# Graph attention layer: row normalisation, projection, masked softmax and residual sum

A Trainium2 kernel in raw Bass, and a series of changes to it. Each change is traced through the code, then its result is given.

The kernel normalises the 32 tiles of `x`, turns each on TensorE through the banks in `banks_t`, splits it into fp16 high and low parts, and projects it with `w_hi` and `w_lo` into banks 6 and 7, from which ScalarE's `keep_h` fills `h_sb`. Column `F` of `h_sb` for the first eight tiles is spread over all partitions and turned by `exp_c` into the first 1,024 columns of `c_row`. VectorE combines `c_row`, `g_col` and the adjacency tiles, which arrive through a ring of `R` = 4 slots, into edge weights that are split into `p_hi` and `p_lo` and multiplied with `v_sb` into eight PSUM banks. For each of the four groups of eight row blocks, the sums are divided by their denominators, added to `x_sb`, left in `rows_sb` and stored; for the first three groups ScalarE first copies the sums to `rows_sb`. Every engine has its own instruction stream, and only counted semaphores order one engine against another.

## The inputs

The reference program's inputs, by name, type and shape:

~~~text
x: float32 [4096, 256]
adj: int32 [4096, 4096]
L0_gnn_W: float32 [256, 256]
L0_gnn_a1: float32 [256]
L0_gnn_a2: float32 [256]
~~~

## The kernel

This version passes the check below. Parts that the changes do not touch are left out, as marked.

~~~python
import concourse.bass as bass
from concourse import mybir
from contextlib import ExitStack
import math
def gat_layer(nc, x, adj, adj_t, w, w_t, a1, a2, out):
    fp32, fp16, u32 = mybir.dt.float32, mybir.dt.float16, mybir.dt.uint32
    ALU, ACT, AX = mybir.AluOpType, mybir.ActivationFunctionType, mybir.AxisListType
    P = 128
    N, F = x.shape
    T = N // P
    KC = F // P
    FW = F + 2
    FD = F + 1
    FP = F + 32
    EPS = 1e-5
    W_PARTS = (slice(0, F), slice(F, FW))
    RB = 8
    NG = T // RB
    WG = RB * P
    HALF = RB // 2
    U = 8
    Q = T // U
    R = 4
    AHEAD = 2
    LATE = 4
    CLOSING = 3
    ROWS_TOGETHER = ((0, 2), (2, 4), (4, 6), (6, 7), (7, 8))
    SOON = T - LATE
    BUSY_START, BUSY_SUMS = 1, 1
    XB = 4
    CT = 512 // P
    CW = CT * P
    PARTS = {0: ((0, 2), (2, 4), (4, 6), (6, 8)), 1: ((0, 4), (4, 8))}
    LOW_PARTS = {0: ((0, 4), (4, 8)), 1: ((0, 4), (4, 8))}
    X_CHUNKS = [(0, 2), (2, 4)] + [(a, a + XB) for a in range(XB, T, XB)]
    BATCHES = [(0, 2), (2, 4), (4, 8), (8, 12), (12, 18), (18, 24), (24, 32)]
    BATCH_OF = {t: m for m, (a, b) in enumerate(BATCHES) for t in range(a, b)}
    BY_VECTOR = [26]
    BY_SCALAR = [0, 1] + list(range(4, 14, 2)) + [15, 19, 21, 23, 24, 25, 29]
    BY_GPSIMD = [2] + list(range(3, 15, 2)) + [14, 16, 17, 18, 20, 22, 27, 28, 30, 31]
    HIGH_BY_VECTOR = []
    HIGH_BY_SCALAR = [2, 6] + list(range(14, T, 2))
    HIGH_BY_GPSIMD = [0, 4, 8, 10, 12]
    SHIFTED = [0, 2, 3, 4, 5, 6]
    KEPT_BY_VECTOR = []
    KEPT_BY_SCALAR = list(range(0, T))
    RN = 8
    RT = 8
    HN_UP = 2.0 ** 11
    W_UP = 2.0 ** 15
    P_UP = 2.0 ** 15
    H_DOWN = 2.0 ** -15
    ONE_UP = 2.0 ** 14
    DEN_LOW = 2.0 ** -6 * P_UP * ONE_UP
    DEN_TINY = 1e-30
    NEG_INF = -9e15
    SLOPE = 0.2
    GC = 4
    D_MARGIN = 1.05 * 2.0 ** 20
    H_UP = HN_UP * W_UP * H_DOWN
    NORM_TINY = 1e-36
    ctx = ExitStack()
    with ctx:
        def sb(name, shape, dt=fp32):
            return ctx.enter_context(nc.sbuf_tensor(name, shape, dt))
        def sem(name):
            return ctx.enter_context(nc.semaphore(name))
# ... lines 68 to 105 left out
        d_most = sb("d_most", [P, 1])
        d_up = sb("d_up", [P, 1])
        d_top = sb("d_top", [P, 1])
        d_early = sb("d_early", [P, 1])
        d_safe = sb("d_safe", [P, 1])
        gp_args = sb("gp_args", [P, 2, T])
# ... lines 112 to 117 left out
        warm = sb("warm", [P, 1])
        den = sb("den", [P, T])
        inv_den = sb("inv_den", [P, T])
        c_turned = sb("c_turned", [T, P])
        den_least = sb("den_least", [P, 1])
        den_low = sb("den_low", [P, 1])
        den_is_low = sb("den_is_low", [P, 1])
        plain_needed = sb("plain_needed", [1, 1], mybir.dt.int32)
        unit = sb("unit", [P, 1])
        s_col = sb("s_col", [P, T])
        d_col = sb("d_col", [P, T])
        row_max = sb("row_max", [P, 2])
        row_sum = sb("row_sum", [P, 1])
        row_inv = sb("row_inv", [P, 2])
        c_flat = nc.dram_tensor("c_flat", [T, P], fp32, kind="Internal").ap()
        ps = ctx.enter_context(nc.psum_tensor("ps", [P, 8, 512], fp32))
        bank_w, bank_n, bank_d, bank_s = 4, 1, 0, 4
        bank_h = 6
        banks_t = (2, 3, 1)
        TB = len(banks_t)
        LAST_IN_BANK_D_TURNED = max(t for t in range(T) if t % TB == TB - 1)
        a_rows_turned = ps[:, bank_h + 1, 0:2 * KC]
        a_turned = a_rows_turned.rearrange("p (n c) -> p n c", c=KC)
        a_cols = ident_a[:].rearrange("p (c n) -> p c n", n=2)[:, 0:P // 2 + 2:P // 2 + 1, :]
        wa_in_psum = ps[:, bank_w:bank_w + KC, P:P + 2]
        w_in_psum = ps[:, bank_w:bank_w + KC, 0:2 * (P + 2)].rearrange("p c (o n) -> p c o n", o=KC)[:, :, :, 0:P]
        def in_halves(kept_w):
            return kept_w[:, :, 0:F].rearrange("p c (o n) -> p c o n", o=KC)
        x_loaded = [sem(f"x_loaded{m}") for m in range(len(X_CHUNKS))]
        a_loaded = sem("a_loaded")
        a_all_turned = sem("a_all_turned")
        a_kept = sem("a_kept")
        norm_tiny_ready = sem("norm_tiny_ready")
        wa_scale_ready = sem("wa_scale_ready")
        pool_step = sem("pool_step")
        scales_ready = sem("scales_ready")
# ... lines 154 to 177 left out
        hnt_hi_ready = sem("hnt_hi_ready")
        hnt_lo_ready = sem("hnt_lo_ready")
        h_done = sem("h_done")
        h_kept = sem("h_kept")
        d_part_ready = sem("d_part_ready")
        d_turned = sem("d_turned")
        c_bias_ready = sem("c_bias_ready")
        g_args_ready = sem("g_args_ready")
        gp_args_ready = sem("gp_args_ready")
        w2_ready = sem("w2_ready")
        part_lo_ready = [sem(f"part_lo_ready{t}") for t in PARTS]
        v_hi_vector = sem("v_hi_vector")
        v_hi_scalar = sem("v_hi_scalar")
        v_hi_gpsimd = sem("v_hi_gpsimd")
        h_kept_vector = sem("h_kept_vector")
        d_most_ready = sem("d_most_ready")
        d_all_spread = sem("d_all_spread")
        d_top_ready = sem("d_top_ready")
        d_early_ready = sem("d_early_ready")
        d_safe_ready = sem("d_safe_ready")
        c_exp_ready = sem("c_exp_ready")
        c_col_ready = sem("c_col_ready")
        s_spread = sem("s_spread")
        gp_ready = sem("gp_ready")
        v_lo_ready = sem("v_lo_ready")
        v_ones_ready = sem("v_ones_ready")
        weights_ready = sem("weights_ready")
        p_hi_ready = sem("p_hi_ready")
        p_lo_ready = sem("p_lo_ready")
        slot_free = sem("slot_free")
        rows_done = sem("rows_done")
        rows_kept = sem("rows_kept")
        den_ready = sem("den_ready")
        inv_den_ready = sem("inv_den_ready")
        out_ready = sem("out_ready")
        last_stored = sem("last_stored")
        rows_free = sem("rows_free")
        c_blocks_ready = sem("c_blocks_ready")
        c_flat_stored = sem("c_flat_stored")
        c_row_loaded = sem("c_row_loaded")
        out_stored = [sem(f"out_stored{k}") for k in range(RB)]
        low_ready = sem("low_ready")
        low_counted = sem("low_counted")
# ... lines 221 to 245 left out
        def turned(part, t):
            ring = hnt_hi if part == "hi" else hnt_lo
            return ring[:, :, t % RT * P:(t % RT + 1) * P]
        def parts_of(table, t, m):
            k0, k1 = table[t][m]
            return slice(k0 * P, k1 * P), m == len(table[t]) - 1, m + 1
        def high_part_of(t):
            for tiles_of, ready in ((HIGH_BY_VECTOR, v_hi_vector), (HIGH_BY_SCALAR, v_hi_scalar),
                                    (HIGH_BY_GPSIMD, v_hi_gpsimd)):
                if t in tiles_of:
                    return ready, tiles_of.index(t) + 1
        def kept(t):
            for tiles_of, ready in ((KEPT_BY_VECTOR, h_kept_vector), (KEPT_BY_SCALAR, h_kept)):
                if t in tiles_of:
                    return ready, tiles_of.index(t) + 1
        def all_kept(engine):
            engine.wait_ge(h_kept, len(KEPT_BY_SCALAR))
            if KEPT_BY_VECTOR:
                engine.wait_ge(h_kept_vector, len(KEPT_BY_VECTOR))
        def in_chunks(bank):
            return ps[:, bank, 0:F].rearrange("p (c n) -> p c n", c=KC)
        block = ctx.enter_context(nc.Block())
        @block.sync
        def _(sp):
            sp.dma_start(w_nat[:], w_v).then_inc(w_nat_loaded, 16)
            for m, (t0, t1) in enumerate(X_CHUNKS):
                sp.dma_start(x_sb[:, t0:t1, :], x_v[:, t0:t1, :]).then_inc(x_loaded[m], 16)
            def load_edges(u, t, g):
                sp.dma_start(adj_sb[:, u % R, :], edges[bass.ds(t * P, P), bass.ds(g * WG, WG)])\
                  .then_inc(adj_loaded[u % R], 16)
            def load_tiles(g, q, first):
                for u in range(U):
                    if u >= R or not first:
                        sp.wait_ge(weights_ready, g * T + q * U + (u - R + 1))
                    load_edges(u, q * U + u, g)
            load_tiles(0, 0, True)
            def load_c(g):
                sp.dma_start(c_row[:, g * WG:(g + 1) * WG],
                             c_flat.rearrange("t p -> (t p)")[g * WG:(g + 1) * WG].partition_broadcast(P))\
                  .then_inc(c_row_loaded, 16)
            load_tiles(0, 1, False)
            sp.wait_ge(c_flat_stored, 16 * (P // T))
            for g in range(1, NG):
                load_c(g)
                if 1 + g < Q:
                    load_tiles(0, 1 + g, False)
            with sp.Fori(1, NG) as g:
                with sp.Fori(0, Q) as q:
                    load_tiles(g, q, False)
            for k in range(RB):
                sp.wait_ge(out_ready, (NG - 1) * RB + k + 1)
                sp.dma_start(out_v[:, (NG - 1) * RB + k, :], rows_sb[:, k, 0:F]).then_inc(last_stored, 16)
            sp.wait_ge(plain_known, 1)
            needed = sp.value_load(plain_needed[0:1, 0:1], min_val=0, max_val=1)
            with sp.If(needed > 0):
                sp.wait_ge(last_stored, 16 * RB)
                sp.sem_inc(stores_complete, 1)
                sp.wait_ge(d_row_kept, 1)
                sp.dma_start(c_flat, c_turned[:]).then_inc(d_flat_stored, 16)
                sp.wait_ge(d_flat_stored, 16)
                sp.dma_start(d_row[:], c_flat.rearrange("t p -> (t p)").partition_broadcast(P)).then_inc(d_row_loaded, 16)
                with sp.Fori(0, T) as b:
                    sp.dma_start(adj_rows, adj.bitcast(u32)[bass.ds(b * P, P), :]).then_inc(adj_rows_loaded, 16)
                    sp.wait_ge(block_out_ready, b + 1)
                    sp.dma_start(out_v[:, bass.ds(b, 1), :], rows_sb[:, 0:1, 0:F]).then_inc(block_stored, 16)
                    sp.wait_ge(block_stored, b * 16 + 16)
                    sp.sem_inc(blocks_finished, 1)
            sp.wait_ge(last_stored, 16 * RB)
        @block.gpsimd
        def _(pool):
# ... lines 316 to 323 left out
            def normalise(t):
                pool.wait_ge(rstd_ready, BATCH_OF[t] + 1)
                if t >= RN:
                    pool.wait_ge(hn_turned, t - RN + 1)
                nc.gpsimd.tensor_scalar(hn_sb[:, t % RN, :], x_sb[:, t, :], moments[:, t, 0:1], rstd[:, t:t + 1],
                                        ALU.subtract, ALU.mult).then_inc(hn_gpsimd_ready, 1)
            def value_hi(t):
                pool.wait_ge(*kept(t + 1))
                nc.gpsimd.tensor_copy(v_sb[:, t:t + 2, 0, 0:F], h_sb[:, t:t + 2, 0:F]).then_inc(v_hi_gpsimd, 1)
            pool.wait_ge(norms_ready, 1)
            nc.gpsimd.tensor_scalar(wa_norm[:], norms[:, 0:1], norms[:, 1:2], W_UP ** 2, ALU.mult, ALU.mult)\
# ... lines 335 to 348 left out
            pool.wait_ge(wa_hi_ready, 1)
            nc.gpsimd.tensor_copy(w2_hi[:], w_hi[:, :, F + 1:FW].to_broadcast([P, KC, P])).then_inc(w2_ready, 1)
            normalise(9)
            normalise(11)
# ... lines 353 to 371 left out
            with pool.Fori(0, NG - 1) as g:
                for k in range(RB):
                    pool.wait_ge(out_ready, g * RB + (k + 1))
                    pool.dma_start(out_v[:, bass.ds(g * RB + k, 1), :], rows_sb[:, k:k + 1, 0:F])\
                        .then_inc(out_stored[k], 16)
# ... lines 377 to 380 left out
        def _(act):
            def std_of(m):
                t0, t1 = BATCHES[m]
                act.wait_ge(moments_ready, t1)
                nc.scalar.activation(std[:, t0:t1], moments[:, t0:t1, 1], ACT.Sqrt,
                                     bias=eps_sb[:, 0:1], scale=HN_UP ** -2).then_inc(std_ready, 1)
            def keep_h(t):
                act.wait_ge(h_done, t + 1)
                nc.scalar.activation(h_sb[:, t, :], ps[:, bank_h + t % 2, 0:FW], ACT.Copy, scale=H_DOWN)\
                    .then_inc(h_kept, 1)
            def normalise(t):
                act.wait_ge(shift_ready, SHIFTED.index(BATCH_OF[t]) + 1)
                if t >= RN:
                    act.wait_ge(hn_turned, t - RN + 1)
                nc.scalar.activation(hn_sb[:, t % RN, :], x_sb[:, t, :], ACT.Identity, bias=shift[:, t:t + 1],
                                     scale=rstd[:, t:t + 1]).then_inc(hn_scalar_ready, 1)
            for n, a in enumerate((a1, a2)):
                act.dma_start(a_rows[n * KC:(n + 1) * KC, :], a.rearrange("(c p) -> c p", p=P)).then_inc(a_loaded, 16)
            def split_hn_hi(t):
                act.wait_ge(hn_turned, t + 1)
                if t >= RT:
                    act.wait_ge(h_done, t - RT + 1)
                nc.scalar.activation(turned("hi", t), in_chunks(banks_t[t % TB]), ACT.Relu).then_inc(hnt_hi_ready, 1)
            def value_hi(t):
                act.wait_ge(*kept(t + 1))
                nc.scalar.activation(v_sb[:, t:t + 2, 0, 0:F], h_sb[:, t:t + 2, 0:F], ACT.Copy).then_inc(v_hi_scalar, 1)
            def exp_c(m):
                k0, k1 = PARTS[0][m]
                bank, column = bank_s + k0 // CT, k0 % CT * P
                act.wait_ge(c_bias_ready, 1)
                act.wait_ge(s_spread, k0 // CT + 1)
                nc.scalar.activation(c_row[:, k0 * P:k1 * P], ps[:, bank, column:column + (k1 - k0) * P], ACT.Exp,
                                     bias=exp_bias[:, 0:1], scale=exp_scale[:, 0:1]).then_inc(c_exp_ready, 1)
            def hi_part(t, m):
                part, last, count = parts_of(PARTS, t, m)
                act.wait_ge(gp_ready, 1)
                if last:
                    act.wait_ge(weights_ready, t + 1)
                else:
                    act.wait_ge(part_weights_ready[t], count)
                nc.scalar.activation(p_hi[:, t, part], p_sb[:, t, part], ACT.Copy, scale=p_scale[:, t:t + 1])\
                    .then_inc(p_hi_ready if last else part_hi_ready[t], 1)
            def exp_gp(tiles, n):
                act.wait_ge(gp_args_ready, n)
                nc.scalar.activation(gp[:, :, tiles], gp_args[:, :, tiles], ACT.Exp).then_inc(gp_ready, 1)
            def split_hi(u, t, n):
                act.wait_ge(weights_ready, n + (u + 1))
                act.wait_ge(slot_free, n + (u + 1))
                nc.scalar.activation(p_hi[:, u % R, :], p_sb[:, u % R, :], ACT.Copy, scale=p_scale[:, bass.ds(t, 1)])\
                    .then_inc(p_hi_ready, 1)
# ... lines 431 to 594 left out
            def keep_rows(g):
                for k in range(RB):
                    act.wait_ge(rows_free, g * RB + (k + 1))
                    act.wait_ge(rows_done, g * RB + (k + 1))
                    nc.scalar.activation(rows_sb[:, k, :], ps[:, k, 0:FD], ACT.Copy).then_inc(rows_kept, 1)
                act.sem_inc(slot_free, 1)
            def tiles_later(g, ahead):
                for u in range(U):
                    if u == ahead:
                        keep_rows(g - 1)
                    split_hi(u, u, g * T)
                with act.Fori(1, Q) as q:
                    for u in range(U):
                        split_hi(u, q * U + u, g * T + q * U)
# ... lines 609 to 621 left out
        def _(dve):
            steps = [0]
            def link(instruction):
                steps[0] += 1
                instruction.then_inc(dve_step, 1)
                dve.wait_ge(dve_step, steps[0])
            def stats_of(t):
                for m, (t0, _) in enumerate(X_CHUNKS):
                    if t == t0:
                        dve.wait_ge(x_loaded[m], 16)
                nc.vector.bn_stats(stats[:, t, :], x_sb[:, t, :]).then_inc(stats_ready, 1)
            def gather(t):
                dve.wait_ge(stats_ready, t + 1)
                nc.vector.bn_aggr(moments[:, t, :], stats[:, t, :]).then_inc(moments_ready, 1)
            def rstd_of(m):
                dve.wait_ge(std_ready, m + 1)
                batch = slice(*BATCHES[m])
                nc.vector.reciprocal(rstd[:, batch], std[:, batch]).then_inc(rstd_ready, 1)
            def shift_of(m):
                batch = slice(*BATCHES[m])
                dve.wait_ge(rstd_ready, m + 1)
                nc.vector.scalar_tensor_tensor(out=shift[:, batch], in0=moments[:, batch, 0], scalar=-1.0,
                                               in1=rstd[:, batch], op0=ALU.mult, op1=ALU.mult).then_inc(shift_ready, 1)
            def split_hn_lo(t):
                dve.wait_ge(hnt_hi_ready, t + 1)
                nc.vector.scalar_tensor_tensor(out=turned("lo", t), in0=in_chunks(banks_t[t % TB]), scalar=0.0,
                                               in1=turned("hi", t), op0=ALU.max, op1=ALU.subtract)\
                    .then_inc(hnt_lo_ready, 1)
            def normalise(t):
                dve.wait_ge(rstd_ready, BATCH_OF[t] + 1)
                if t >= RN:
                    dve.wait_ge(hn_turned, t - RN + 1)
                nc.vector.tensor_scalar(hn_sb[:, t % RN, :], x_sb[:, t, :], moments[:, t, 0:1], rstd[:, t:t + 1],
                                        ALU.subtract, ALU.mult).then_inc(hn_vector_ready, 1)
            def value_lo(t):
                dve.wait_ge(*high_part_of(t))
                nc.vector.tensor_tensor(v_sb[:, t:t + 2, 1, 0:F], h_sb[:, t:t + 2, 0:F], v_sb[:, t:t + 2, 0, 0:F], ALU.subtract)\
                    .then_inc(v_lo_ready, 1)
            def weights_part(t, m):
                part, last, _ = parts_of(PARTS, t, m)
                dve.wait_ge(c_exp_ready, len([e for _, e in PARTS[0] if e <= PARTS[t][m][1]]))
                if m == 0:
                    dve.wait_ge(gp_ready, 1)
                    dve.wait_ge(adj_loaded[t], 16)
                nc.vector.scalar_tensor_tensor(out=p_sb[:, t, part], in0=c_row[:, part], scalar=g_col[:, t:t + 1],
                                               in1=adj_sb[:, t, part], op0=ALU.max, op1=ALU.min)\
                    .then_inc(weights_ready if last else part_weights_ready[t], 1)
            def low_part(t, m):
                part, last, count = parts_of(LOW_PARTS, t, m)
                k1 = LOW_PARTS[t][m][1]
                if last:
                    dve.wait_ge(p_hi_ready, t + 1)
                else:
                    n = [i for i, (_, e) in enumerate(PARTS[t]) if e == k1][0]
                    dve.wait_ge(part_hi_ready[t], n + 1)
                nc.vector.scalar_tensor_tensor(out=p_lo[:, t, part], in0=p_sb[:, t, part], scalar=p_scale[:, t:t + 1],
                                               in1=p_hi[:, t, part], op0=ALU.mult, op1=ALU.subtract)\
                    .then_inc(p_lo_ready if last else part_lo_ready[t], 1)
            def edge_weights(u, t, loads, g):
                dve.wait_ge(adj_loaded[u % R], loads)
                nc.vector.scalar_tensor_tensor(out=p_sb[:, u % R, :], in0=c_row[:, bass.ds(g * WG, WG)],
                                               scalar=g_col[:, bass.ds(t, 1)], in1=adj_sb[:, u % R, :],
                                               op0=ALU.max, op1=ALU.min).then_inc(weights_ready, 1)
            def split_lo(u, t, n):
                dve.wait_ge(p_hi_ready, n + (u + 1))
                nc.vector.scalar_tensor_tensor(out=p_lo[:, u % R, :], in0=p_sb[:, u % R, :], scalar=p_scale[:, bass.ds(t, 1)],
                                               in1=p_hi[:, u % R, :], op0=ALU.mult, op1=ALU.subtract)\
                    .then_inc(p_lo_ready, 1)
# ... lines 690 to 818 left out
            split_hn_lo(27)
            split_hn_lo(28)
            value_lo(8)
            split_hn_lo(29)
            dve.wait_ge(h_kept, SOON - 1)
            nc.vector.tensor_reduce(d_most[:], h_sb[:, 0:SOON - 1, F + 1], AX.X, ALU.max).then_inc(d_most_ready, 1)
            split_hn_lo(30)
            split_hn_lo(31)
            dve.wait_ge(h_kept, SOON)
            dve.wait_ge(d_most_ready, 1)
            nc.vector.tensor_scalar(d_up[:], h_sb[:, SOON - 1, F + 1:FW], d_most[:, 0:1], 1 / H_DOWN, ALU.max, ALU.mult)\
                .then_inc(d_part_ready, 1)
            dve.wait_ge(d_all_spread, 1)
            nc.vector.tensor_reduce(d_top[:], ps[:, bank_d, 0:LATE * P], AX.X, ALU.max).then_inc(d_top_ready, 1)
            dve.wait_ge(d_turned, 1)
            nc.vector.tensor_reduce(d_early[:], ps[:, banks_t[-1], 0:P], AX.X, ALU.max).then_inc(d_early_ready, 1)
            dve.wait_ge(d_top_ready, 1)
            dve.wait_ge(d_early_ready, 1)
            nc.vector.tensor_scalar(d_safe[:], d_top[:], d_early[:, 0:1], D_MARGIN, ALU.max, ALU.add).then_inc(d_safe_ready, 1)
            dve.wait_ge(scales_ready, 5)
            dve.wait_ge(d_safe_ready, 1)
            nc.vector.tensor_scalar(exp_bias[:], d_safe[:], exp_scale[:, 2:3], None, ALU.mult).then_inc(c_bias_ready, 1)
            dve.wait_ge(c_bias_ready, 1)
            nc.vector.tensor_scalar(gp_args[:, 0, 0:R], h_sb[:, 0:R, F + 1], exp_scale[:, 1:2],
                                    exp_bias[:, 0:1], ALU.mult, ALU.add).then_inc(g_args_ready, 1)
            dve.wait_ge(g_args_ready, 1)
            nc.vector.tensor_scalar(gp_args[:, 1, 0:R], gp_args[:, 0, 0:R], 0.25, math.log(P_UP), ALU.mult, ALU.add)\
                .then_inc(gp_args_ready, 1)
            value_lo(10)
            weights_part(0, 0)
            weights_part(0, 1)
# ... lines 850 to 857 left out
            dve.wait_ge(c_bias_ready, 1)
            nc.vector.tensor_scalar(gp_args[:, 0, R:T], h_sb[:, R:T, F + 1], exp_scale[:, 1:2],
                                    exp_bias[:, 0:1], ALU.mult, ALU.add).then_inc(g_args_ready, 1)
            edge_weights(2, 2, 16, 0)
# ... lines 862 to 965 left out
            def group_den(g):
                dve.wait_ge(rows_kept, g * RB + RB)
                nc.vector.tensor_scalar(den[:, bass.ds(g * RB, RB)], rows_sb[:, :, F], den_scale[:, 0:1],
                                        DEN_TINY, ALU.mult, ALU.max).then_inc(den_ready, 1)
            def group_inverse(g):
                dve.wait_ge(den_ready, g + 1)
                nc.vector.reciprocal(inv_den[:, bass.ds(g * RB, RB)], den[:, bass.ds(g * RB, RB)])\
                    .then_inc(inv_den_ready, 1)
            def rows_out(g, k):
                b = g * RB + k
                dve.wait_ge(inv_den_ready, g + 1)
                nc.vector.scalar_tensor_tensor(out=rows_sb[:, k:k + 1, 0:F], in0=rows_sb[:, k:k + 1, 0:F],
                                               scalar=inv_den[:, bass.ds(b, 1)], in1=x_sb[:, bass.ds(b, 1), :],
                                               op0=ALU.mult, op1=ALU.add).then_inc(out_ready, 1)
            def tiles(g, q, first, rows):
                for u in range(U):
                    if rows and u == 0:
                        group_den(g - 1)
                    edge_weights(u, q * U + u, g * (32 * Q) + q * 32 + 16 * (u // R + 1), g)
                    if rows and u == 0:
                        group_inverse(g - 1)
                    if u > 0 or not first:
                        split_lo(u - 1, q * U + (u - 1), g * T + q * U)
                    if rows:
                        rows_out(g - 1, u)
# ... lines 991 to 997 left out
            for k, k1 in ROWS_TOGETHER:
# ... lines 999 to 1003 left out
                if k == 0:
                    dve.wait_ge(rows_free, (NG - 1) * RB + RB)
                for n in range(k1 - k):
                    nc.vector.scalar_tensor_tensor(out=rows_sb[:, k + n, 0:F], in0=ps[:, k + n, 0:F],
# ... lines 1008 to 1015 left out
            with dve.If(needed > 0):
                link(nc.vector.tensor_scalar(unit[:], wa_norm[:], 1.0 / H_UP, None, ALU.mult))
                nc.vector.tensor_scalar(d_col[:], h_sb[:, :, F + 1], unit[:, 0:1], None, ALU.mult).then_inc(d_col_ready, 1)
                link(nc.vector.tensor_scalar(s_col[:], h_sb[:, :, F], unit[:, 0:1], None, ALU.mult))
                dve.wait_ge(stores_complete, 1)
                dve.wait_ge(d_row_loaded, 16)
                SCORE_STEPS = 8
                with dve.Fori(0, T) as b:
                    def ordered(step, instruction):
                        instruction.then_inc(score_step, 1)
                        dve.wait_ge(score_step, b * SCORE_STEPS + (step + 1))
# ... lines 1027 to 1052 left out
        def _(pe):
            pe.sem_inc(slot_free, R)
            def keep_busy(bank, count):
                for _ in range(count):
                    nc.tensor.matmul(ps[:, bank, 0:P], ones[:], ones[:], start=True, stop=True)
# ... lines 1058 to 1063 left out
            pe.wait_ge(a_loaded, 32)
            nc.tensor.transpose(a_rows_turned, a_rows[:], ident[0:2 * KC, 0:2 * KC]).then_inc(a_all_turned, 1)
            keep_busy(bank_h, BUSY_SUMS)
            def turn_w(c, o):
                out = ps[:, bank_w + c, o * P:(o + 1) * P + 2]
                beside = ident_a[:, 0:P + 2] if o else ident_a[:, 2:P + 4]
                return nc.tensor.matmul(out, w_nat[:, o, c * P:(c + 1) * P], beside, start=False, stop=(o == KC - 1))
# ... lines 1071 to 1073 left out
            pe.wait_ge(sumsq_ready, 2)
            nc.tensor.matmul(ps[:, bank_n, 0:2], ones[:], sumsq[:], start=True, stop=True).then_inc(sumsq_summed, 1)
            turn_w(0, 1).then_inc(w_turned, 1)
            turn_w(1, 0)
            turn_w(1, 1).then_inc(w_turned, 1)
            def turn(t):
                for tiles_of, ready in ((BY_VECTOR, hn_vector_ready), (BY_SCALAR, hn_scalar_ready),
                                        (BY_GPSIMD, hn_gpsimd_ready)):
                    if t in tiles_of:
                        pe.wait_ge(ready, tiles_of.index(t) + 1)
                if t >= TB:
                    pe.wait_ge(hnt_lo_ready, t - TB + 1)
                for c in range(KC):
                    last = nc.tensor.transpose(ps[:, banks_t[t % TB], c * P:(c + 1) * P],
                                               hn_sb[:, t % RN, c * P:(c + 1) * P], ident[:])
                last.then_inc(hn_turned, 1)
            def bank_of(t):
                return ps[:, bank_h + t % 2, 0:FW]
            def project_hi(t):
                pe.wait_ge(hnt_hi_ready, t + 1)
                if t >= 2:
                    pe.wait_ge(*kept(t - 2))
                if t == 0:
                    pe.wait_ge(w_hi_ready, KC)
                    pe.wait_ge(wa_hi_ready, 1)
                for c in range(KC):
                    nc.tensor.matmul(bank_of(t), turned("hi", t)[:, c, :], w_hi[:, c, 0:FW], start=(c == 0), stop=False)
            def project_w_lo(t):
                if t == 0:
                    pe.wait_ge(w_lo_ready, KC + 1)
                for c in range(KC):
                    nc.tensor.matmul(bank_of(t), turned("hi", t)[:, c, :], w_lo[:, c, 0:FW], start=False, stop=False)
            def project_lo(t):
                pe.wait_ge(hnt_lo_ready, t + 1)
                for c in range(KC):
                    last = nc.tensor.matmul(bank_of(t), turned("lo", t)[:, c, :], w_hi[:, c, 0:FW],
                                            start=False, stop=(c == KC - 1))
                last.then_inc(h_done, 1)
            def turn_s(t):
                pe.wait_ge(*kept(t))
                last = nc.tensor.transpose(ps[:, bank_s + t // CT, t % CT * P:(t % CT + 1) * P],
                                           h_sb[:, t, F:F + 1].to_broadcast([P, P]), ident[:])
                if t % CT == CT - 1:
                    last.then_inc(s_spread, 1)
            def spread_d():
                pe.wait_ge(w2_ready, 1)
                pe.wait_ge(hnt_hi_ready, T)
                a = SOON % RT * P
                for c in range(KC):
                    last = nc.tensor.matmul(ps[:, bank_d, 0:LATE * P], w2_hi[:, c, :], hnt_hi[:, c, a:a + LATE * P],
                                            start=(c == 0), stop=(c == KC - 1))
                last.then_inc(d_all_spread, 1)
            def turn_d():
                pe.wait_ge(d_part_ready, 1)
                pe.wait_ge(hnt_lo_ready, LAST_IN_BANK_D_TURNED + 1)
                nc.tensor.transpose(ps[:, banks_t[-1], 0:P], d_up[:, 0:1].to_broadcast([P, P]), ident[:]).then_inc(d_turned, 1)
            keep_busy(bank_h, 3)
            turn(0)
            turn(1)
            project_hi(0)
            project_w_lo(0)
            project_lo(0)
            project_hi(1)
            project_w_lo(1)
            turn(2)
            turn_s(0)
            project_lo(1)
            turn(3)
            project_hi(2)
            project_w_lo(2)
            project_lo(2)
            project_hi(3)
            project_w_lo(3)
            project_lo(3)
            turn(4)
            turn_s(1)
            turn_s(2)
            turn(5)
            turn(6)
            project_hi(4)
            project_w_lo(4)
            project_lo(4)
            turn(7)
            project_hi(5)
            project_w_lo(5)
            project_lo(5)
            project_hi(6)
            project_w_lo(6)
            project_lo(6)
            turn(8)
            project_hi(7)
            project_w_lo(7)
            project_lo(7)
            turn(9)
            turn(10)
            project_hi(8)
            project_w_lo(8)
            turn_s(3)
            turn(11)
            project_lo(8)
            project_hi(9)
            project_w_lo(9)
            project_lo(9)
            project_hi(10)
            project_w_lo(10)
            project_lo(10)
            turn(12)
            turn(13)
            project_hi(11)
            project_w_lo(11)
            project_lo(11)
            turn(14)
            project_hi(12)
# ... lines 1187 to 1243 left out
            project_w_lo(26)
            project_lo(26)
            turn(30)
            turn(31)
            project_hi(27)
            project_w_lo(27)
            project_lo(27)
            spread_d()
            project_hi(28)
            project_w_lo(28)
            turn_d()
            project_lo(28)
            project_hi(29)
            project_w_lo(29)
            project_lo(29)
            turn_s(4)
            turn_s(5)
            project_hi(30)
            project_w_lo(30)
            project_lo(30)
            project_hi(31)
            project_w_lo(31)
            project_lo(31)
            turn_s(6)
            turn_s(7)
            def product(u, t, k, part, v, start, stop):
                width = F if v else FD
                return nc.tensor.matmul(ps[:, k, 0:width], part[:, u % R, k * P:(k + 1) * P],
                                        v_sb[:, bass.ds(t, 1), v, 0:width],
                                        start=start, stop=stop, skip_group_check=True)
            def sums(u, t, n, g, first):
                pe.wait_ge(p_hi_ready, n + (u + 1))
                for k in range(RB):
                    if first:
                        pe.wait_ge(rows_kept, (g - 1) * RB + (k + 1))
                    product(u, t, k, p_hi, 0, first, False)
                    product(u, t, k, p_hi, 1, False, False)
                pe.wait_ge(p_lo_ready, n + (u + 1))
                for k in range(RB):
                    done = product(u, t, k, p_lo, 0, False, False)
                done.then_inc(slot_free, 1)
            def sums_in_parts(t):
                for m, (k0, k1) in enumerate(PARTS[t]):
                    _, last, count = parts_of(PARTS, t, m)
                    if last:
                        pe.wait_ge(p_hi_ready, t + 1)
                    else:
                        pe.wait_ge(part_hi_ready[t], count)
                    for k in range(k0, k1):
                        if t == 0 and k == bank_h:
                            pe.wait_ge(*kept(T - 2))
                        if t == 0 and k == bank_h + 1:
                            pe.wait_ge(*kept(T - 1))
                        product(t, t, k, p_hi, 0, t == 0, False)
                        product(t, t, k, p_hi, 1, False, False)
# ... lines 1299 to 1307 left out
            def last_sums(t, n, closing):
                for k in range(RB):
                    for u in range(U - closing, U):
                        if k == 0:
                            pe.wait_ge(p_lo_ready, n + (u + 1))
                        product(u, t + u, k, p_hi, 0, False, False)
                        product(u, t + u, k, p_hi, 1, False, False)
                        done = product(u, t + u, k, p_lo, 0, False, u == U - 1)
                        if u < U - 1 and k == RB - 1:
                            done.then_inc(slot_free, 1)
                    done.then_inc(rows_done, 1)
            def tiles(g, q, first, last, closing=2):
                n = g * T + q * U
                for u in range(U - closing if last else U):
                    sums(u, q * U + u, n, g, first and u == 0)
                if last:
                    last_sums(q * U, n, closing)
            def group(g, closing):
                tiles(g, 0, True, False)
                with pe.Fori(1, Q - 1) as q:
                    tiles(g, q, False, False)
                tiles(g, Q - 1, False, True, closing)
            pe.wait_ge(v_ones_ready, 1)
            def first_group(q, closing):
                for u in range(U - closing):
                    pe.wait_ge(v_lo_ready, q * (U // 2) + (u // 2 + 1))
                    sums(u, q * U + u, q * U, 0, False)
# ... lines 1335 to 1348 left out
            pe.wait_ge(low_ready, 1)
            nc.tensor.matmul(ps[0:1, 0, 0:1], den_is_low[:], ones[:, 0:1], start=True, stop=True).then_inc(low_counted, 1)
            pe.wait_ge(plain_known, 1)
            needed = pe.value_load(plain_needed[0:1, 0:1], min_val=0, max_val=1)
            with pe.If(needed > 0):
                pe.wait_ge(d_col_ready, 1)
                nc.tensor.transpose(ps[0:T, 0, 0:P], d_col[:], ident[:]).then_inc(d_col_turned, 1)
                with pe.Fori(0, T) as b:
                    def turn_weights(n):
                        for c in range(GC):
                            j = (n * GC + c) * P
                            last = nc.tensor.transpose(ps[:, 1 + n % 2, c * P:(c + 1) * P], scores[:, j:j + P], ident[:])
                        last.then_inc(weights_turned, 1)
                    pe.wait_ge(exp_ready, b + 1)
                    turn_weights(0)
                    for n in range(T // GC):
# ... lines 1365 to 1367 left out
                        for c in range(GC):
                            half = 2 + 2 * (n % 2) + c // 2
                            last = nc.tensor.matmul(ps[:, 0, 0:F], rows_sb[:, half, (c % 2) * P:(c % 2 + 1) * P],
                                                    h_sb[:, n * GC + c, 0:F], start=(n + c == 0),
                                                    stop=(n * GC + c == T - 1))
                    last.then_inc(block_done, 1)
def kernel(x, adj, L0_gnn_W, L0_gnn_a1, L0_gnn_a2):
    import numpy as np
# ... lines 1376 to 1388 left out
    args = [nc.dram_tensor(name, a.shape, mybir.dt.from_np(a.dtype), kind="ExternalInput").ap()
            for name, a in arrays.items()]
    out = nc.dram_tensor("out", arrays["x"].shape, mybir.dt.float32, kind="ExternalOutput").ap()
# ... lines 1392 to 1394 left out
~~~

## The check

Each version is built for the chip and then run in the instruction-level simulator with its race detector on. The run must end, and the outputs must be finite and agree with the reference within bounds. A version can fail by a data race (a PSUM bank conflict among them), a semaphore race, a deadlock, NaN or inf, wrong values, a read of memory that it has not written, or a refusal by the build. The simulator fills memory that was never written with NaN and refuses most reads of bytes that still belong to an earlier tile.

## Change 1, to the kernel above

~~~diff
--- before.py
+++ after.py
@@ -1136,7 +1136,6 @@
             project_hi(1)
             project_w_lo(1)
             turn(2)
-            turn_s(0)
             project_lo(1)
             turn(3)
             project_hi(2)
@@ -1146,8 +1145,6 @@
             project_w_lo(3)
             project_lo(3)
             turn(4)
-            turn_s(1)
-            turn_s(2)
             turn(5)
             turn(6)
             project_hi(4)
~~~

The change removes the calls `turn_s(0)`, `turn_s(1)` and `turn_s(2)` from the PE stream and leaves the other five `turn_s` calls in place. Two things are to be checked: whether `s_spread` reaches every count that `exp_c` waits for, and whether columns `0` to `3 * P` of bank `bank_s` hold the values of tiles 0 to 2 when `exp_c` reads them.

`s_spread` is incremented by `turn_s` only `if t % CT == CT - 1`, with `CT` = 4. Those calls are `turn_s(3)` and `turn_s(7)`, and both remain. `exp_c` waits for `k0 // CT + 1`, which is 1, 1, 2, 2 over `PARTS[0]`. Two increments cover all four waits, so no engine is held here.

Bank `bank_s` is bank 4, which is also `bank_w`. `turn_w(0, 1)` writes `o * P:(o + 1) * P + 2`, columns 128 to 257, and the writes with `o` = 0 cover columns 0 to 129, so transposed W ends at column 257. `turn_s(3)` writes columns 384 to 511. Columns 258 to 383 lay in the range 256 to 383 that `turn_s(2)` wrote.

`exp_c(0)` reads columns 0 to 255, which are written but hold W and its attention columns instead of scores; that second fault gives wrong numbers without stopping the run. `exp_c(1)` has `k0` = 2 and reads columns 256 to 511, including the 126 columns left without a value. The semaphore lets this read through, and it touches unwritten PSUM before any output can be compared.

Verdict: it reads memory that it has not written, or goes out of bounds.

Result: the version read memory that it had not written, or went out of bounds.

~~~text
RuntimeError: Attempt to read data for psum tensor ps (id: 1) accessed memory that's partially uninitialized
~~~

## Change 2, to the kernel above

~~~diff
--- before.py
+++ after.py
@@ -28,8 +28,6 @@
     SOON = T - LATE
     BUSY_START, BUSY_SUMS = 1, 1
     XB = 4
-    CT = 512 // P
-    CW = CT * P
     PARTS = {0: ((0, 2), (2, 4), (4, 6), (6, 8)), 1: ((0, 4), (4, 8))}
     LOW_PARTS = {0: ((0, 4), (4, 8)), 1: ((0, 4), (4, 8))}
     X_CHUNKS = [(0, 2), (2, 4)] + [(a, a + XB) for a in range(XB, T, XB)]
@@ -130,12 +128,12 @@
         row_sum = sb("row_sum", [P, 1])
         row_inv = sb("row_inv", [P, 2])
         c_flat = nc.dram_tensor("c_flat", [T, P], fp32, kind="Internal").ap()
+        s_flat = nc.dram_tensor("s_flat", [RB, P], fp32, kind="Internal").ap()
         ps = ctx.enter_context(nc.psum_tensor("ps", [P, 8, 512], fp32))
-        bank_w, bank_n, bank_d, bank_s = 4, 1, 0, 4
+        bank_w, bank_n, bank_d, bank_e = 4, 1, 4, 5
         bank_h = 6
-        banks_t = (2, 3, 1)
+        banks_t = (2, 3, 1, 0)
         TB = len(banks_t)
-        LAST_IN_BANK_D_TURNED = max(t for t in range(T) if t % TB == TB - 1)
         a_rows_turned = ps[:, bank_h + 1, 0:2 * KC]
         a_turned = a_rows_turned.rearrange("p (n c) -> p n c", c=KC)
         a_cols = ident_a[:].rearrange("p (c n) -> p c n", n=2)[:, 0:P // 2 + 2:P // 2 + 1, :]
@@ -197,7 +195,8 @@
         d_safe_ready = sem("d_safe_ready")
         c_exp_ready = sem("c_exp_ready")
         c_col_ready = sem("c_col_ready")
-        s_spread = sem("s_spread")
+        s_stored = sem("s_stored")
+        s_loaded = sem("s_loaded")
         gp_ready = sem("gp_ready")
         v_lo_ready = sem("v_lo_ready")
         v_ones_ready = sem("v_ones_ready")
@@ -275,9 +274,16 @@
                   .then_inc(adj_loaded[u % R], 16)
             def load_tiles(g, q, first):
                 for u in range(U):
-                    if u >= R or not first:
-                        sp.wait_ge(weights_ready, g * T + q * U + (u - R + 1))
+                    if first and u < R:
+                        continue
+                    sp.wait_ge(weights_ready, g * T + q * U + (u - R + 1))
                     load_edges(u, q * U + u, g)
+            for u in range(R):
+                load_edges(u, u, 0)
+            sp.wait_ge(*kept(RB - 1))
+            sp.dma_start(s_flat.rearrange("t p -> p t"), h_sb[:, 0:RB, F], allow_slow_non_contiguous=True).then_inc(s_stored, 16)
+            sp.wait_ge(s_stored, 16)
+            sp.dma_start(c_row[:, 0:WG], s_flat.rearrange("t p -> (t p)").partition_broadcast(P)).then_inc(s_loaded, 16)
             load_tiles(0, 0, True)
             def load_c(g):
                 sp.dma_start(c_row[:, g * WG:(g + 1) * WG],
@@ -406,10 +412,9 @@
                 nc.scalar.activation(v_sb[:, t:t + 2, 0, 0:F], h_sb[:, t:t + 2, 0:F], ACT.Copy).then_inc(v_hi_scalar, 1)
             def exp_c(m):
                 k0, k1 = PARTS[0][m]
-                bank, column = bank_s + k0 // CT, k0 % CT * P
                 act.wait_ge(c_bias_ready, 1)
-                act.wait_ge(s_spread, k0 // CT + 1)
-                nc.scalar.activation(c_row[:, k0 * P:k1 * P], ps[:, bank, column:column + (k1 - k0) * P], ACT.Exp,
+                act.wait_ge(s_loaded, 16)
+                nc.scalar.activation(c_row[:, k0 * P:k1 * P], c_row[:, k0 * P:k1 * P], ACT.Exp,
                                      bias=exp_bias[:, 0:1], scale=exp_scale[:, 0:1]).then_inc(c_exp_ready, 1)
             def hi_part(t, m):
                 part, last, count = parts_of(PARTS, t, m)
@@ -831,7 +836,7 @@
             dve.wait_ge(d_all_spread, 1)
             nc.vector.tensor_reduce(d_top[:], ps[:, bank_d, 0:LATE * P], AX.X, ALU.max).then_inc(d_top_ready, 1)
             dve.wait_ge(d_turned, 1)
-            nc.vector.tensor_reduce(d_early[:], ps[:, banks_t[-1], 0:P], AX.X, ALU.max).then_inc(d_early_ready, 1)
+            nc.vector.tensor_reduce(d_early[:], ps[:, bank_e, 0:P], AX.X, ALU.max).then_inc(d_early_ready, 1)
             dve.wait_ge(d_top_ready, 1)
             dve.wait_ge(d_early_ready, 1)
             nc.vector.tensor_scalar(d_safe[:], d_top[:], d_early[:, 0:1], D_MARGIN, ALU.max, ALU.add).then_inc(d_safe_ready, 1)
@@ -1109,12 +1114,6 @@
                     last = nc.tensor.matmul(bank_of(t), turned("lo", t)[:, c, :], w_hi[:, c, 0:FW],
                                             start=False, stop=(c == KC - 1))
                 last.then_inc(h_done, 1)
-            def turn_s(t):
-                pe.wait_ge(*kept(t))
-                last = nc.tensor.transpose(ps[:, bank_s + t // CT, t % CT * P:(t % CT + 1) * P],
-                                           h_sb[:, t, F:F + 1].to_broadcast([P, P]), ident[:])
-                if t % CT == CT - 1:
-                    last.then_inc(s_spread, 1)
             def spread_d():
                 pe.wait_ge(w2_ready, 1)
                 pe.wait_ge(hnt_hi_ready, T)
@@ -1125,8 +1124,7 @@
                 last.then_inc(d_all_spread, 1)
             def turn_d():
                 pe.wait_ge(d_part_ready, 1)
-                pe.wait_ge(hnt_lo_ready, LAST_IN_BANK_D_TURNED + 1)
-                nc.tensor.transpose(ps[:, banks_t[-1], 0:P], d_up[:, 0:1].to_broadcast([P, P]), ident[:]).then_inc(d_turned, 1)
+                nc.tensor.transpose(ps[:, bank_e, 0:P], d_up[:, 0:1].to_broadcast([P, P]), ident[:]).then_inc(d_turned, 1)
             keep_busy(bank_h, 3)
             turn(0)
             turn(1)
@@ -1136,7 +1134,6 @@
             project_hi(1)
             project_w_lo(1)
             turn(2)
-            turn_s(0)
             project_lo(1)
             turn(3)
             project_hi(2)
@@ -1146,8 +1143,6 @@
             project_w_lo(3)
             project_lo(3)
             turn(4)
-            turn_s(1)
-            turn_s(2)
             turn(5)
             turn(6)
             project_hi(4)
@@ -1168,7 +1163,6 @@
             turn(10)
             project_hi(8)
             project_w_lo(8)
-            turn_s(3)
             turn(11)
             project_lo(8)
             project_hi(9)
@@ -1256,16 +1250,12 @@
             project_hi(29)
             project_w_lo(29)
             project_lo(29)
-            turn_s(4)
-            turn_s(5)
             project_hi(30)
             project_w_lo(30)
             project_lo(30)
             project_hi(31)
             project_w_lo(31)
             project_lo(31)
-            turn_s(6)
-            turn_s(7)
             def product(u, t, k, part, v, start, stop):
                 width = F if v else FD
                 return nc.tensor.matmul(ps[:, k, 0:width], part[:, u % R, k * P:(k + 1) * P],
~~~

The change replaces the `turn_s` transposes by a DMA trip through `s_flat` into `c_row`, gives `banks_t` a fourth bank, and moves `bank_d` and the `d_up` transpose to banks 4 and 5. Two things are to be checked: whether `s_loaded` orders the load of `c_row` before `exp_c` rewrites it in place, and whether banks 0, 4 and 5 have no pending reader at each new write.

SP waits for `kept(RB - 1)`, `h_kept` at 8, stores to `s_flat`, waits for `s_stored` at 16, then fills all 1,024 columns `c_row[:, 0:WG]` with one DMA. The Trainium skill's DMA page says that the full 16 means all data has landed, so `act.wait_ge(s_loaded, 16)` puts each in-place Exp behind the whole load. All this precedes SP's first `weights_ready` wait. Edge tiles 0 to 3 are issued earlier, and `continue` skips them later. `load_c` starts at column 1,024. The order holds.

In bank 0, `turn(t)` waits from tile 4 on for `hnt_lo_ready` at `t - TB + 1`, so `split_hn_lo(t - 4)`, itself behind the high split, has read the bank. `project_lo(31)` waits for 32 before any product. For banks 4 and 5, `project_hi(0)` and `project_w_lo(0)` wait for the finished W splits ahead of `spread_d` and `turn_d`. Products there wait through `part_hi_ready`, `part_weights_ready`, `c_exp_ready` and `c_bias_ready` for `d_safe_ready`, which follows both reductions. No reader is pending at a new write.

Verdict: it passes the check.

Result: the version passed the check.

## Change 3, to the kernel above

~~~diff
--- before.py
+++ after.py
@@ -1256,16 +1256,12 @@
             project_hi(29)
             project_w_lo(29)
             project_lo(29)
-            turn_s(4)
-            turn_s(5)
             project_hi(30)
             project_w_lo(30)
             project_lo(30)
             project_hi(31)
             project_w_lo(31)
             project_lo(31)
-            turn_s(6)
-            turn_s(7)
             def product(u, t, k, part, v, start, stop):
                 width = F if v else FD
                 return nc.tensor.matmul(ps[:, k, 0:width], part[:, u % R, k * P:(k + 1) * P],
~~~

The change removes the calls `turn_s(4)`, `turn_s(5)`, `turn_s(6)` and `turn_s(7)`, the last four of the eight transposes that spread column `F` of `h_sb`. Two things are to be checked: whether bank `bank_s + 1` holds the values of tiles 4 to 7 when `exp_c` reads it, and whether `s_spread` reaches every count that `exp_c` waits for.

`t // CT` is 1 for tiles 4 to 7, so the four removed calls were the spread into bank 5. `turn_w(1, 0)` and `turn_w(1, 1)` wrote columns 0 to 257 of that bank earlier, with transposed W and its attention columns. `exp_c(2)` reads columns 0 to 255 and would take W for scores; `exp_c(3)` reads columns 256 to 511, nearly all beyond W. Bank 5 therefore lacks the scores, but each read stands behind `act.wait_ge(s_spread, k0 // CT + 1)`, so the wait is reached first.

`s_spread` rises only at tiles 3 and 7. `turn_s(3)` stays and `turn_s(7)` is gone, which leaves one increment. `exp_c(0)` and `exp_c(1)` wait for 1 and run, taking `c_exp_ready` to 2. `exp_c(2)` has `k0` = 4 and waits for 2.

With no second increment, ScalarE parks there, and its strict FIFO queue (the Trainium skill's PSUM page) holds all that follows. Part 2 of tile 0 ends at 6, so `weights_part(0, 2)` waits for `c_exp_ready` at 3 and VectorE parks. Neither engine can be released.

Verdict: it deadlocks.

Result: the version deadlocked.

~~~text
DeadlockException: Deadlock detected!
simulate(): machine quiescent with 36 timeline(s) still parked — deadlock:
  core 0 I-1483: parked on SemWait { wait: SyncWait { sync_type: semaphore, id: 166, ant_name: Some("c_exp_ready"), wait_mode: sem_ge_imm, wait_value: Some(3), wait_reg: None }, receive_overhead_ns: 7 }
  core 0 I-1485: parked on DeviceAcquire { device: Engine { engine: DVE, component: WAIT_STAGE }, role: OTHER, parts: DeviceParts { mask: 65535, mode: 0 } }
  core 0 I-1487: parked on DeviceAcquire { device: Engine { engine: DVE, component: WAIT_STAGE }, role: OTHER, parts: DeviceParts { mask: 65535, mode: 0 } }
  core 0 I-1489: parked on DeviceAcquire { device: Engine { engine: DVE, component: WAIT_STAGE }, role: OTHER, parts: DeviceParts { mask: 65535, mode: 0 } }
[cut]
~~~
